# A change to a kernel

A Trainium2 kernel in raw Bass. Each change is traced through the code before it is run; then its result is given, and at the end why.

## The inputs

From the reference program:

~~~python
kernel_name = 'mk_sandwich_d2_jaxref_r8_c09c84'
~~~

The reference program's inputs, by name, type and shape:

~~~text
L0_attn_x: float32 [16, 512, 128]
L0_attn_w_qkv: float32 [3072, 128]
L0_attn_w_out: float32 [128, 1024]
L0_ffn_centroids: float32 [8, 128]
L0_ffn_ln_g: float32 [128]
L0_ffn_ln_b: float32 [128]
L0_ffn_w1: float32 [8, 128, 512]
L0_ffn_b1: float32 [8, 512]
L0_ffn_w2: float32 [8, 512, 128]
L0_ffn_b2: float32 [8, 128]
L1_attn_Wqkv: float32 [128, 384]
L1_attn_bqkv: float32 [384]
L1_attn_Wout: float32 [128, 128]
L1_attn_bout: float32 [128]
L1_ffn_W1: float32 [128, 512]
L1_ffn_b1: float32 [512]
L1_ffn_quantum_phases: float32 [512]
L1_ffn_quantum_weights_real: float32 [512]
L1_ffn_quantum_weights_imag: float32 [512]
L1_ffn_W2: float32 [512, 128]
L1_ffn_b2: float32 [128]
~~~

## The kernel

This version passes the check below. Parts that the changes do not touch are left out, as marked.

~~~python
from collections import namedtuple
from contextlib import ExitStack
import numpy as np
import concourse.bass as bass
from concourse import mybir
F32 = mybir.dt.float32
F32R = mybir.dt.float32r
BF16 = mybir.dt.bfloat16
I32 = mybir.dt.int32
ALU = mybir.AluOpType
ACT = mybir.ActivationFunctionType
AX_X = mybir.AxisListType.X
# ... lines 13 to 16 left out
def l0_attention(nc, x_in, w_l0, wo_l0, rope_l0, masks_q, masks_k, ident_in, x1, mean, comb1):
    NB, T, C = x_in.shape
# ... lines 19 to 25 left out
    QD = 32
# ... lines 27 to 29 left out
    SCALE = HD ** -0.5
    x_v = x_in.rearrange("b (t p) c -> b p t c", p=128)
    with ExitStack() as ctx:
        def sb(name, shape, dt=F32):
            return ctx.enter_context(nc.sbuf_tensor("a_" + name, shape, dt))
        def ps(name, shape):
            return ctx.enter_context(nc.psum_tensor("a_" + name, shape, F32))
        def sem(name):
            return ctx.enter_context(nc.semaphore("a_" + name))
# ... lines 39 to 46 left out
        ones = sb("ones", [128, QD])
# ... lines 48 to 78 left out
        proj = [ps(f"proj{k}", [128, HALF]) for k in range(2)]
        s_ps = [ps(f"s{k}", [128, HALF]) for k in range(2)]
        t_ps = [ps(f"t{k}", [128, HALF]) for k in range(2)]
        o_ps = ps("o", [128, HALF])
        y_ps = ps("y", [128, HALF])
# ... lines 84 to 151 left out
        def due(s, at, before, left):
            return (s - at) % PAIRS == 0 and before >= at and left + at >= PAIRS
        def batch_of(b, s, at):
            return b + (s - at) // PAIRS
        def program(engine, step):
# ... lines 157 to 159 left out
            with engine.Fori(1, NB // 2 - 1) as i:
# ... lines 161 to 201 left out
        def _(pool):
            nc.gpsimd.memset(neg_half[:], -0.5).then_inc(const_set, 1)
            nc.gpsimd.memset(ones[:], 1.0).then_inc(const_set, 1)
# ... lines 205 to 239 left out
        def _(act):
# ... lines 241 to 274 left out
            def exponentials(m, sm):
                if sm % 2 == 0 and not (isinstance(m, int) and m < 4):
                    act.wait_ge(av_done, m - 2)
                for h in range(2):
# ... lines 279 to 281 left out
                    for c in range(2):
                        rows = slice(64 * c, 64 * c + 64)
                        nc.scalar.activation(dst[rows, :, 64 * c:64 * c + HB], src[rows], ACT.Exp,
                                             scale=SCALE).then_inc(exp_done, 1)
# ... lines 286 to 308 left out
        def _(dve):
# ... lines 310 to 321 left out
            def normalised(b):
                dve.wait_ge(comb_ready, b + 1)
                for t in range(NT):
                    ins = nc.vector.tensor_scalar(xpre[:, t, :], xpre[:, t, :], mv1[:, t, 0:1], comb[:, t:t + 1],
                                                  ALU.subtract, ALU.mult)
                ins.then_inc(xn_ready, 1)
            def turned_low(b, k):
                dve.wait_ge(xnT_hi_ready, b + 1)
                nc.vector.tensor_tensor(xnT_lo[k][:], turn[:], xnT_hi[k][:], ALU.subtract).then_inc(xnT_ready, 1)
# ... lines 331 to 334 left out
            nc.vector.tensor_tensor(w_lo[:], w_whole, w_hi[:], ALU.subtract).then_inc(w_ready, 1)
# ... lines 336 to 348 left out
            def output(b):
                dve.wait_ge(rstd2_ready, b + 1)
                for t in range(NT):
                    ins = nc.vector.tensor_scalar(ysb[:, t, :], ysb[:, t, :], mv2[:, t, 0:1],
                                                  rstd2[:, t:t + 1], ALU.subtract, ALU.mult)
# ... lines 354 to 422 left out
        def _(pe):
# ... lines 424 to 443 left out
            def rows(quad, chunk):
                for t in range(NT):
                    for half in range(2):
                        ins = nc.tensor.matmul(y_ps[:, t * 128:(t + 1) * 128],
                                               oT[:, 2 * (chunk % 2) + half, t * 128:(t + 1) * 128],
                                               wo_sb[:, 2 * chunk + half, :], start=(chunk, t, half) == (0, 0, 0),
                                               stop=True, skip_group_check=True)
# ... lines 451 to 469 left out
            def mask(bank, table):
                for c in range(2):
                    for h in range(2):
                        rows = slice(HD * h, HD * h + HD)
                        nc.tensor.matmul(bank[h][64 * c:64 * c + 64, 0:NT * HB], identb[rows, HD * h:HD * h + HD],
                                         table[rows, c, :], start=True, stop=True, skip_group_check=True)
# ... lines 476 to 483 left out
            def max_scores(s):
                mask(s_ps, mq)
                for t in range(NT):
                    for c in range(2):
                        at = 128 * t + 64 * c
                        for h in range(2):
                            rows = slice(HD * h, HD * h + HD)
                            ins = nc.tensor.matmul(s_ps[h][64 * c:64 * c + 64, HB * t:HB * (t + 1)],
                                                   qB[s % 2][rows, at:at + 64], kB[s % 2][rows, at:at + HB],
                                                   start=False, stop=True, skip_group_check=True)
                            if t == NT - 1 and c == 1:
                                ins.then_inc(s_done, 1)
            def shifted_scores(s):
                mask(t_ps, mk)
                for t in range(NT):
                    for c in range(2):
                        at = 128 * t + 64 * c
                        width = min(HB, T - at)
                        for h in range(2):
                            rows = slice(HD * h, HD * h + HD)
                            nc.tensor.matmul(t_ps[h][64 * c:64 * c + 64, HB * t:HB * t + width],
                                             kT[s % 4][rows, at:at + 64], qT[s % 4][rows, at:at + width],
                                             start=False, stop=True, skip_group_check=True)
            def shifts(m, s):
                pe.wait_ge(max_done, 2 * m + 2)
                for h in range(2):
                    for t in range(NT):
                        def shift(c, first, width, tile, frm):
                            return nc.tensor.matmul(t_ps[h][64 * c:64 * c + 64, first:first + width],
                                                    nmax[s % 2][:, h, tile:tile + 1].to_broadcast([128, 64]),
                                                    identb[:, frm:frm + width], start=False, stop=True,
                                                    skip_group_check=True)
# ... lines 516 to 520 left out
            def sums(k_p):
                for t in range(NT):
                    for i in range(4):
                        ins = nc.tensor.matmul(o_ps[QD * i:QD * (i + 1), 128 * t:128 * t + widths[t]], ones[:],
                                               pT[k_p][i][:, BAND * t:BAND * t + widths[t]], start=t == 0,
                                               stop=t == NT - 1, skip_group_check=True)
                ins.then_inc(den_done, 1)
            def weighted_values(chunk, k_v, k_p, half):
                for t in range(NT):
                    for i in range(4):
                        col = (4 * chunk + i) * HD + QD * half
                        ins = nc.tensor.matmul(o_ps[QD * i:QD * (i + 1), 128 * t:128 * t + widths[t]],
                                               v_sb[k_v][:, t, col:col + QD],
                                               pT[k_p][i][:, BAND * t:BAND * t + widths[t]], start=t == 0,
                                               stop=t == NT - 1, skip_group_check=True)
# ... lines 536 to 551 left out
                    pe.wait_ge(norm_done, 2 * quad + 2)
                    if chunk == 0 and before >= LAG_ROWS + PAIRS:
                        pe.wait_ge(y_copied, batch_of(b, s, LAG_ROWS))
                    rows(quad, chunk)
                if s % 2 == 1 and alive(LAG_REST, before, left):
                    quad, chunk = quad_of(b, s, LAG_REST)
                    pe.wait_ge(norm_done, 2 * quad + 1)
                    weighted_values(chunk, k if s >= LAG_REST else 1 - k, chunk % 2, 1)
                if formed("v", s, left):
                    bv, kv, nv = v_unit(b, k, s)
                    bank = bank_of(b, k, s, "v", before, left)
                    if s == V_FIRST:
                        pe.wait_ge(xnT_ready, bv + 1)
                    value(kv, nv, bank, scores_next)
                else:
                    scores_next()
                if maxima:
                    max_scores((s - LAG_MAX) % PAIRS)
                if shifted:
                    shifted_scores((s - LAG_EXP) % PAIRS)
                    shifts(n - LAG_EXP, (s - LAG_EXP) % PAIRS)
                if s % 2 == 1 and alive(LAG_SUM, before, left):
                    quad, chunk = quad_of(b, s, LAG_SUM)
                    pe.wait_ge(exp_done, 8 * quad + 8)
                    if before >= LAG_SUM + 2:
                        pe.wait_ge(norm_done, 2 * quad)
                    sums(chunk % 2)
                if s % 2 == 0 and alive(LAG_HEAD, before, left):
                    quad, chunk = quad_of(b, s, LAG_HEAD)
                    pe.wait_ge(rden_done, quad + 1)
                    if chunk == 0:
                        use, _, _ = use_of(b if s >= LAG_HEAD else b - 1, k, V_FIRST - 1, "v", left + s - V_FIRST + 1)
                        pe.wait_ge(copied, use + 1)
                    weighted_values(chunk, k if s >= LAG_HEAD else 1 - k, chunk % 2, 0)
            program(pe, step)
def routing(nc, x1, pos, mean, comb, cent_t, ln_g, ln_b, ident_in, ones_in, before_in, sorted_x):
    _, TILES, C = x1.shape
    E = cent_t.shape[1]
    CAP = TILES * 128 // E
    G4 = 4
    DIGITS = 8
    TIES = 3
    with ExitStack() as ctx:
        def sb(name, shape, dt=F32):
            return ctx.enter_context(nc.sbuf_tensor("b_" + name, shape, dt))
        def ps(name, shape):
            return ctx.enter_context(nc.psum_tensor("b_" + name, shape, F32))
        def sem(name):
            return ctx.enter_context(nc.semaphore("b_" + name))
        cent = sb("cent", [128, E])
        gamma = sb("gamma", [128, 1])
        beta = sb("beta", [128, 1])
        ident = sb("ident", [128, 128])
        ones = sb("ones", [128, 128], BF16)
        before = sb("before", [128, 128], BF16)
        zz = [sb(f"zz{k}", [128, G4, C]) for k in range(2)]
        nT = [sb(f"nT{k}", [128, G4 * 128]) for k in range(2)]
        score = sb("score", [128, E, TILES])
        sign = sb("sign", [128, E, TILES], I32)
        key = sb("key", [128, E, TILES], I32)
        half_i = sb("half_i", [128, E, TILES], I32)
        half_j = sb("half_j", [128, E, TILES], I32)
        hi1 = sb("hi1", [128, E, TILES])
        lo1 = sb("lo1", [128, E, TILES])
        free = sb("free", [128, TILES])
        place = sb("place", [128, TILES])
        a1 = sb("a1", [128, TILES])
        b1 = sb("b1", [128, TILES])
        eq = sb("eq", [128, TILES])
        above = sb("above", [128, TILES])
        above2 = sb("above2", [128, TILES])
        tied = sb("tied", [128, TILES], BF16)
        taken = sb("taken", [128, TILES], BF16)
        run = sb("run", [128, TILES])
        rank = sb("rank", [128, TILES])
        junk = sb("junk", [128, TIES, TILES])
        junk3 = sb("junk3", [128, TIES])
        steps = sb("steps", [128, DIGITS, TIES])
        first = sb("first", [128, TIES])
        base = sb("base", [128, 1])
# ... lines 632 to 638 stand in the diff
        tp = [ps(f"tp{k}", [128, 512]) for k in range(2)]
        sp_ps = [ps(f"sp{k}", [128, 512]) for k in range(2)]
        tot = ps("tot", [128, 512])
        pre_ps = ps("pre", [128, 512])
        all_ps = ps("all", [128, 512])
        loaded = sem("loaded")
        zz_ready = sem("zz_ready")
        zz_turned = sem("zz_turned")
        nT_ready = sem("nT_ready")
        sc_done = sem("sc_done")
# ... lines 649 to 654 stand in the diff
        pos_ready = sem("pos_ready")
# ... lines 656 to 661 stand in the diff
                one(m, m % 2)
            with engine.Fori(2, GROUPS // 2) as i:
                for k in range(2):
                    one(2 * i + k, k)
        def at_least(m, n):
            return not isinstance(m, int) or m >= n
        block = ctx.enter_context(nc.Block())
        @block.sync
        def _(sp):
            sp.dma_start(cent[:], cent_t).then_inc(loaded, 16)
            sp.dma_start(gamma[:], ln_g).then_inc(loaded, 16)
            sp.dma_start(beta[:], ln_b).then_inc(loaded, 16)
            sp.dma_start(ident[:], ident_in).then_inc(loaded, 16)
            sp.dma_start(ones[:], ones_in).then_inc(loaded, 16)
            sp.dma_start(before[:], before_in).then_inc(loaded, 16)
        @block.gpsimd
        def _(pool):
            pool.wait_ge(pos_ready, 1)
            for t in range(TILES):
                pool.indirect_dma_start(out=sorted_x, out_offset=bass.IndirectOffsetOnAxis(ap=pos[:, t:t + 1], axis=0),
                                        in_=x1[:, t, :], in_offset=None).then_inc(scattered, 16)
            pool.wait_ge(scattered, 16 * TILES)
        @block.scalar
        def _(act):
            act.wait_ge(loaded, 16 * NLOADS)
            def one(m, k):
                act.wait_ge(zz_turned, m + 1)
                if at_least(m, 2):
# ... lines 690 to 695 stand in the diff
            def scores(m, k):
                pe.wait_ge(nT_ready, m + 1)
                if at_least(m, 2):
                    pe.wait_ge(sc_kept, m - 1)
                for t in range(G4):
                    ins = nc.tensor.matmul(sp_ps[k][:, t * E:(t + 1) * E], nT[k][:, t * 128:(t + 1) * 128], cent[:],
                                           start=True, stop=True)
                ins.then_inc(sc_done, 1)
            def one(m, k):
                pe.wait_ge(zz_ready, m + 1)
                if at_least(m, 2):
                    pe.wait_ge(nT_ready, m - 1)
                for t in range(G4):
                    ins = nc.tensor.transpose(tp[k][:, t * 128:(t + 1) * 128], zz[k][:, t, :], ident[:])
                ins.then_inc(zz_turned, 1)
                if at_least(m, 1):
# ... lines 712 to 725 stand in the diff
        @block.vector
        def _(dve):
            chained = [0]
            def link(ins):
                chained[0] += 1
                ins.then_inc(chain, 1)
                dve.wait_ge(chain, chained[0])
            link(nc.vector.memset(base[:], 0.0))
            nc.vector.memset(free[:], 1.0)
            nc.vector.memset(place[:], 0.0)
# ... lines 736 to 746 stand in the diff
                                      sp_ps[k][:, 0:G4 * E].rearrange("p (t e) -> p e t", e=E)).then_inc(sc_kept, 1)
            def one(m, k):
                if at_least(m, 2):
                    dve.wait_ge(zz_turned, m - 1)
                for u in range(G4):
                    t = m * G4 + u
                    ins = nc.vector.tensor_scalar(zz[k][:, u, :], x1[:, t, :], mean[:, bass.ds(t, 1)],
                                                  comb[:, bass.ds(t, 1)], ALU.subtract, ALU.mult)
                ins.then_inc(zz_ready, 1)
                if at_least(m, 2):
                    kept(m - 2, k)
            groups(dve, one)
            for m in range(GROUPS - 2, GROUPS):
                kept(m, m % 2)
            dve.wait_ge(sc_kept, GROUPS)
            bits = score[:].bitcast(I32)
            link(nc.vector.tensor_scalar(sign[:], bits, 31, -2 ** 31, ALU.arith_shift_right, ALU.bitwise_or))
            link(nc.vector.tensor_tensor(key[:], bits, sign[:], ALU.bitwise_xor))
            nc.vector.tensor_scalar(half_i[:], key[:], 16, 0xffff, ALU.arith_shift_right, ALU.bitwise_and)
# ... lines 766 to 772 stand in the diff
                    step[0] += 1
                    ins.then_inc(chain, 1)
                    dve.wait_ge(chain, PER * e + done + step[0])
                totals = [0]
# ... lines 777 to 796 stand in the diff
                                                                 float(4 ** d), tries_base[:], ALU.mult, ALU.add)
                            step[0] += 2
                            ins.then_inc(chain, 1)
                            nc.vector.scalar_tensor_tensor(thr[:], digit[:], float(4 ** d), thr[:],
                                                           ALU.mult, ALU.add).then_inc(chain, 1)
                            dve.wait_ge(chain, PER * e + done + step[0] - 1)
                        else:
                            link(nc.vector.scalar_tensor_tensor(thr[:], digit[:], 1.0, thr[:], ALU.mult, ALU.add))
                def ranked(flags_done, n):
                    flags_done.then_inc(tied_ready, 1)
                    dve.wait_ge(rank_ready, n)
                    link(nc.vector.tensor_tensor_scan(run[:], one_col[:], all_ps[:, 0:TILES], 0.0, ALU.mult, ALU.add))
                    link(nc.vector.tensor_tensor(run[:], run[:], all_ps[:, 0:TILES], ALU.subtract))
                    link(nc.vector.tensor_tensor(rank[:], run[:], pre_ps[:, 0:TILES], ALU.add))
                if last:
                    ins = nc.vector.tensor_copy(taken[:], free[:])
                    ranked(ins, 2 * e + 1)
# ... lines 814 to 828 stand in the diff
                    link(nc.vector.tensor_tensor(above[:], above[:], above2[:], ALU.add))
                    link(nc.vector.tensor_tensor(eq[:], eq[:], above[:], ALU.add))
                    ins = nc.vector.tensor_copy(taken[:], eq[:])
                    ranked(ins, 2 * e + 2)
                link(nc.vector.scalar_tensor_tensor(run[:], rank[:], base[:], taken[:], ALU.add, ALU.mult))
                nc.vector.tensor_tensor(place[:], place[:], run[:], ALU.add)
# ... lines 835 to 841 stand in the diff
            nc.vector.tensor_copy(pos[:], place[:]).then_inc(pos_ready, 1)
def expert_ffn(nc, sorted_x, w1_d, b1_d, w2_d, b2_d, ln_g, ln_b, ident_in, sorted_out):
    N, C = sorted_x.shape
    E, _, F = w1_d.shape
    CH = 512
    NT = CH // 128
    NF = F // 128
    U = 4
    TURNS = N // CH // U
    assert N // E == 2 * CH
    x_v = sorted_x.rearrange("(n p t) c -> n p t c", p=128, t=NT)
    o_v = sorted_out.rearrange("(n p t) c -> n p t c", p=128, t=NT)
    with ExitStack() as ctx:
        def sb(name, shape, dt=F32):
            return ctx.enter_context(nc.sbuf_tensor("c_" + name + "_", shape, dt))
        def ps(name, shape):
            return ctx.enter_context(nc.psum_tensor("c_" + name + "_", shape, F32))
        def sem(name):
            return ctx.enter_context(nc.semaphore("c_" + name))
        gamma = sb("gamma", [128, 1])
        beta = sb("beta", [128, 1])
        ident = sb("ident", [128, 128])
        w1 = [sb(f"w1_{k}", [128, F]) for k in range(2)]
        w2 = [sb(f"w2_{k}", [128, NF, C]) for k in range(2)]
        b1 = [sb(f"b1_{k}", [128, NF]) for k in range(2)]
        b2 = [sb(f"b2_{k}", [128, 1]) for k in range(2)]
        xs = [sb(f"xs_{k}", [128, NT, C]) for k in range(U)]
        mv = [sb(f"mv_{k}", [128, NT, 2]) for k in range(U)]
        st = [sb(f"st_{k}", [128, NT, 6]) for k in range(2)]
        rstd = [sb(f"rstd_{k}", [128, NT]) for k in range(U)]
        comb = [sb(f"comb_{k}", [128, NT]) for k in range(U)]
        va = sb("va", [128, NT])
        vb = sb("vb", [128, NT])
        neg_half = sb("neg_half", [128, NT])
        zz = [sb(f"zz_{k}", [128, NT, C]) for k in range(2)]
        z = [sb(f"z_{k}", [128, NT, C]) for k in range(U)]
        hT = [sb(f"hT_{k}", [128, CH]) for k in range(2)]
        gT = [sb(f"gT_{k}", [128, NF, CH]) for k in range(2)]
        yT = sb("yT", [128, CH])
        res = sb("res", [128, NT, C])
        resn = sb("resn", [128, NT, C])
        st2 = sb("st2", [128, NT, 6])
        mv2 = sb("mv2", [128, NT, 2])
        ve2 = sb("ve2", [128, NT])
        rstd2 = sb("rstd2", [128, NT])
        mark = sb("mark", [128, 1])
        in_ps = [ps(f"in_{k}", [128, CH]) for k in range(2)]
        h_ps = [ps(f"h_{k}", [128, CH]) for k in range(2)]
        y_ps = [ps(f"y_{k}", [128, CH]) for k in range(2)]
        back_ps = [ps(f"back_{k}", [128, CH]) for k in range(2)]
        loaded = sem("loaded")
        w_in = [sem(f"w_in{k}") for k in range(2)]
        xs_in = [sem(f"xs_in{k}") for k in range(U)]
        const_set = sem("const_set")
        stat_step = sem("stat_step")
        stats = sem("stats")
        rstd_ready = sem("rstd_ready")
        comb_ready = sem("comb_ready")
        zz_ready = sem("zz_ready")
        turned = sem("turned")
        hT_ready = sem("hT_ready")
        h_done = sem("h_done")
        gelu_done = sem("gelu_done")
        y_done = sem("y_done")
        yT_ready = sem("yT_ready")
        back_done = sem("back_done")
        post_step = sem("post_step")
        var2_ready = sem("var2_ready")
        rstd2_ready = sem("rstd2_ready")
        x2_ready = sem("x2_ready")
        stored = sem("stored")
        def chunks(engine, one):
            for u in range(U):
                one(0, u, u == 0, False)
            with engine.Fori(1, TURNS - 1) as i:
                for u in range(U):
                    one(i, u, False, False)
            for u in range(U):
                one(TURNS - 1, u, False, True)
        block = ctx.enter_context(nc.Block())
        @block.sync
        def _(sp):
            def weights(e, k):
                sp.dma_start(w1[k][:], w1_d[e]).then_inc(w_in[k], 16)
                sp.dma_start(w2[k][:], w2_d[e].rearrange("(f p) c -> p f c", p=128)).then_inc(w_in[k], 16)
                sp.dma_start(b1[k][:], b1_d[e]).then_inc(w_in[k], 16)
# ... lines 928 to 948 left out
            with sp.Fori(0, TURNS - 1) as i:
# ... lines 950 to 953 left out
        def _(pool):
# ... lines 955 to 965 left out
            def one(i, u, first, last):
                c = U * i + u
                if not first:
# ... lines 969 to 974 left out
        def _(act):
            def turn_in(c, k):
                act.wait_ge(turned, c + 1)
                nc.scalar.activation(hT[k % 2][:], in_ps[k % 2][:], ACT.Identity, bias=beta[:],
                                     scale=gamma[:]).then_inc(hT_ready, 1)
            act.wait_ge(loaded, 16 * 3)
            turn_in(0, 0)
            def second(c, u):
                act.wait_ge(y_done, c + 1)
                nc.scalar.activation(yT[:], y_ps[u % 2][:], ACT.Identity, bias=b2[u // 2][:]).then_inc(yT_ready, 1)
            def one(i, u, first, last):
# ... lines 986 to 989 left out
                for f in range(NF):
                    act.wait_ge(h_done, NF * c + f + 1)
                    nc.scalar.activation(gT[u % 2][:, f, :], h_ps[f % 2][:], ACT.Gelu_apprx_tanh,
                                         bias=b1[w][:, f:f + 1]).then_inc(gelu_done, 1)
                    if f == 1 and not first:
# ... lines 995 to 1000 left out
        def _(dve):
# ... lines 1002 to 1017 left out
            def normalised(c, k):
                dve.wait_ge(comb_ready, c + 1)
                for t in range(NT):
                    last = nc.vector.tensor_scalar(zz[k % 2][:, t, :], xs[k][:, t, :], mv[k][:, t, 0:1],
                                                   comb[k][:, t:t + 1], ALU.subtract, ALU.mult)
                last.then_inc(zz_ready, 1)
            def plain(c, k):
                dve.wait_ge(rstd_ready, c + 1)
                for t in range(NT):
                    nc.vector.tensor_scalar(z[k][:, t, :], xs[k][:, t, :], mv[k][:, t, 0:1],
                                            rstd[k][:, t:t + 1], ALU.subtract, ALU.mult)
# ... lines 1029 to 1033 left out
            def link(c, k, ins):
                ins.then_inc(post_step, 1)
                dve.wait_ge(post_step, 5 * c + k)
# ... lines 1037 to 1048 left out
            def output(c, u):
                dve.wait_ge(rstd2_ready, c + 1)
                for t in range(NT):
                    ins = nc.vector.tensor_scalar(resn[:, t, :], res[:, t, :], mv2[:, t, 0:1], rstd2[:, t:t + 1],
                                                  ALU.subtract, ALU.mult)
# ... lines 1054 to 1056 left out
            def one(i, u, first, last):
                c = U * i + u
                if not first:
# ... lines 1060 to 1062 left out
                if not first:
# ... lines 1064 to 1073 left out
        def _(pe):
# ... lines 1075 to 1095 left out
            def one(i, u, first, last):
# ... lines 1097 to 1101 left out
                for f in range(NF):
                    if f >= 2 or not first:
# ... lines 1104 to 1106 left out
                    if f == 1 and not first:
                        second(c - 1, (u - 1) % U)
                    if f == 2 and not first:
# ... lines 1110 to 1115 left out
def l1_attention(nc, x, pos, sorted_rows, mean, rstd, wqk_d, wv_d, bqk_d, bv_d, wo_d, bo_d, rope_d, ident_in):
    _, TILES, C = x.shape
    NT = 4
    T = NT * 128
# ... lines 1120 to 1122 left out
    HP = H // 2
# ... lines 1124 to 1149 left out
    with ExitStack() as ctx:
        def sb(name, shape, dt=F32):
            return ctx.enter_context(nc.sbuf_tensor("d_" + name + "_", shape, dt))
        def ps(name, shape):
            return ctx.enter_context(nc.psum_tensor("d_" + name + "_", shape, F32))
        def sem(name):
            return ctx.enter_context(nc.semaphore("d_" + name))
# ... lines 1157 to 1159 left out
        ones = sb("ones", [2 * HP, T], BF16)
# ... lines 1161 to 1168 left out
        whole = [sb(f"whole{k}", [128, T]) for k in range(2)]
# ... lines 1170 to 1199 left out
        s_ps = [ps(f"s{k}", [128, 2, T]) for k in range(2)]
        t_ps = [ps(f"t{k}", [128, T]) for k in range(3)]
        o_ps = ps("o", [128, T])
# ... lines 1203 to 1242 left out
        def turns(engine, step):
# ... lines 1244 to 1246 left out
            with engine.Fori(1, NB // 2 - 1) as i:
# ... lines 1248 to 1253 left out
        def of(turn, n, at):
            if (n - at) % STEPS:
                return None
            d = (n - at) // STEPS
            e = Turn(turn.n + d, turn.half + (turn.k + d) // 2, (turn.k + d) % 2)
            return None if isinstance(e.n, int) and not 0 <= e.n < NB else e
        def due(uses, n):
            return [what for what, at in uses.items() if (n - at) % STEPS == 0]
# ... lines 1262 to 1264 left out
        for at in range(STAT_IN, STEPS * NB + LAST + 1):
            turn, n = Turn(at // STEPS, 0, 0), at % STEPS
            e = of(turn, n, unit_at(n) - AHEAD)
            if e is not None:
                s_place[unit_at(n), e.n] = len(s_place)
                s_count[unit_at(n), e.n] = max(s_count.values(), default=0) + 2
            for what in due(FOR_DVE, n):
                e = of(turn, n, FOR_DVE[what])
                if e is not None:
                    s_place[what, e.n] = len(s_place)
                    s_count[what, e.n] = max(s_count.values(), default=0) + 1
# ... lines 1276 to 1302 left out
        def _(sp):
# ... lines 1304 to 1307 left out
            for k in range(2):
                sp.dma_start(ks[k][SHIFT:SHIFT + 65:64, :, :], ones[:]).then_inc(stack_set, 16)
# ... lines 1310 to 1326 left out
            def step(turn, n):
                for at, (side, p, slots) in STACK.items():
                    e = of(turn, n, at)
# ... lines 1330 to 1337 left out
        def _(pool):
# ... lines 1339 to 1348 left out
            nc.gpsimd.memset(ones[:], 1.0).then_inc(const_set, 1)
# ... lines 1350 to 1352 left out
            def rope_product(e, c):
                pool.wait_ge(t_read, t_done_by(f"q{c}", e))
                nc.gpsimd.tensor_tensor(prod[:, c, :], prod[:, c, :], rope[:, c, :], ALU.mult).then_inc(roped, 1)
                if c % 2:
                    pool.wait_ge(roped, 4 * e.n + c + 1)
                    nc.gpsimd.tensor_tensor(whole[c // 2][:], prod[:, c - 1, :], prod[:, c, :],
# ... lines 1359 to 1370 left out
            def rests(e, side):
                pool.wait_ge(part1, 2 * e.n + side + 1)
                nc.gpsimd.tensor_tensor(rest[side][:], whole[side][:], part[side][:, 0, :],
                                        ALU.subtract).then_inc(rest_ready, 1)
            def third_parts(e, side):
                pool.wait_ge(part2, 2 * e.n + side + 1)
                nc.gpsimd.tensor_tensor(part[side][:, 2, :], rest[side][:], part[side][:, 1, :],
                                        ALU.subtract).then_inc(part3, 1)
# ... lines 1379 to 1427 left out
        def _(act):
# ... lines 1429 to 1438 left out
            def read(what, e):
                first = isinstance(e.n, int) and e.n < 1
                act.wait_ge(t_formed, t_done_by(what, e))
                bank = t_bank(what, e)
                if what == "turn_in":
                    if not first:
                        act.wait_ge(t_formed, t_done_by("v", earlier(e)))
                    nc.scalar.copy(zT[:], bank[:]).then_inc(t_read, 1)
                if what[0] == "q":
                    c = int(what[1])
                    if c % 2 == 0 and not first:
                        act.wait_ge(whole_ready, 2 * (e.n - 1) + c // 2 + 1)
                    nc.scalar.activation(prod[:, c, :], bank[:], ACT.Identity, bias=bqk[:, c:c + 1]).then_inc(t_read, 1)
                if what == "v":
                    if not first:
# ... lines 1454 to 1457 left out
                if what == "y":
                    if not first:
                        act.wait_ge(yn_ready, 2 * e.n)
                    nc.scalar.copy(yb[:].rearrange("p t c -> p (t c)"), bank[:]).then_inc(t_read, 1)
            def step(turn, n):
# ... lines 1463 to 1477 left out
                for side in range(2):
                    e = of(turn, n, FIRST_PART[side])
                    if e is not None:
# ... lines 1481 to 1483 left out
                        nc.scalar.copy(part[side][:, 0, :], whole[side][:]).then_inc(part1, 1)
# ... lines 1485 to 1490 left out
        def _(dve):
# ... lines 1492 to 1496 left out
            def aggregated(st, mv, ve, step_sem, done, n):
# ... lines 1498 to 1503 left out
                nc.vector.tensor_scalar(ve[:], mv[:, :, 1], 1e-5, None, ALU.add).then_inc(done, 1)
            def normalised(e, half):
# ... lines 1506 to 1509 left out
                for t in range(2 * half, 2 * half + 2):
                    ins = nc.vector.tensor_scalar(zz[:, t, :], x[:, NT * e.n + t, :], mv1[e.k][:, t, 0:1],
                                                  rstd1[e.k][:, t:t + 1], ALU.subtract, ALU.mult)
# ... lines 1513 to 1537 left out
            def output(e, half):
# ... lines 1539 to 1542 left out
                for t in range(2 * half, 2 * half + 2):
                    ins = nc.vector.tensor_scalar(yn[:, t, :], yb[:, t, :], mv2[:, t, 0:1], rstd2[:, t:t + 1],
                                                  ALU.subtract, ALU.mult)
                ins.then_inc(yn_ready, 1)
            def own_steps(turn, n):
# ... lines 1548 to 1561 left out
                for half, at in enumerate((NORM_IN, NORM_IN2)):
                    e = of(turn, n, at)
# ... lines 1564 to 1583 left out
                for half, at in enumerate((NORM_Y, NORM_Y2)):
                    e = of(turn, n, at)
# ... lines 1586 to 1616 left out
        def _(pe):
# ... lines 1618 to 1678 left out
            def weighted(e, g, kt, halves):
# ... lines 1680 to 1685 left out
                for half in halves:
                    cols = slice(half * T // 2, (half + 1) * T // 2)
                    for i in range(GH):
                        ins = nc.tensor.matmul(o_ps[HC * i:HC * (i + 1), cols], v[e.k][:, kt, g * GH + i, :],
                                               pT[kt][i // 2][:, i % 2, cols], start=(kt, half) == (0, 0),
                                               stop=(kt, half) == (NT - 1, 1), skip_group_check=True)
                if halves[-1] == 1:
                    ins.then_inc(av_done, 1)
            def step(turn, n):
# ... lines 1695 to 1721 left out
                for g in range(NG):
                    for at, kt, halves in VALUES:
                        e = of(turn, n, UNITS * g + at)
                        if e is not None:
                            weighted(e, g, kt, halves)
# ... lines 1727 to 1730 left out
def l1_ffn(nc, x, mean, rstd, w1_d, b1_d, phase_d, real_d, imag_d, w2_d, b2_d, ident_in, out):
    _, TILES, C = x.shape
# ... lines 1733 to 1735 left out
    F = w1_d.shape[1]
    NF = F // 128
    U = 2
    TURNS = NCH // U
    INV = 1.0 / (2 * np.pi)
    MAGIC = 1.5 * 2.0 ** 23
    P1 = 6.28125
    P2 = float(np.float32(int((2 * np.pi - P1) * 2 ** 21) / 2 ** 21))
    P3 = float(np.float32(2 * np.pi - P1 - P2))
# ... lines 1745 to 1747 left out
    with ExitStack() as ctx:
        def sb(name, shape, dt=F32):
            return ctx.enter_context(nc.sbuf_tensor("e_" + name + "_", shape, dt))
        def ps(name, shape):
            return ctx.enter_context(nc.psum_tensor("e_" + name + "_", shape, F32))
        def sem(name):
            return ctx.enter_context(nc.semaphore("e_" + name))
        w1 = sb("w1", [128, F])
        w2 = sb("w2", [128, NF, C])
        b1 = sb("b1", [128, NF])
# ... lines 1758 to 1767 left out
        whole = sb("whole", [128, NF])
# ... lines 1769 to 1791 left out
        in_ps = ps("in", [128, CH])
        h_ps = [ps(f"h{k}", [128, CH]) for k in range(NF)]
        y_ps = [ps(f"y{k}", [128, CH]) for k in range(U)]
        loaded = sem("loaded")
        const_set = sem("const_set")
        chain = sem("chain")
# ... lines 1798 to 1818 left out
        def chunks(engine, one):
            for c in range(2 * U):
                one(c, c // U, c % U, c, NCH - c)
            with engine.Fori(2, TURNS - 1) as i:
# ... lines 1823 to 1828 left out
        def _(sp):
            for dst, src in ((ident, ident_in), (w1, w1_d), (phase, phase_d), (b1, b1_d), (real, real_d), (imag, imag_d),
                             (b2, b2_d), (w2, w2_d.rearrange("(f p) c -> p f c", p=128))):
                sp.dma_start(dst[:], src).then_inc(loaded, 16)
            with sp.Fori(0, TURNS) as i:
# ... lines 1834 to 1866 left out
        def _(act):
            act.wait_ge(angles, 1)
            nc.scalar.activation(sine[:], theta[:], ACT.Sin, scale=TURN)
            nc.scalar.activation(cosine[:], quarter[:], ACT.Sin, scale=TURN).then_inc(sines, 1)
# ... lines 1871 to 1873 left out
            def rows(c, k):
# ... lines 1875 to 1877 left out
                for t in range(NT):
                    ins = nc.scalar.activation(yn[k][:, t, :], y_ps[k][:, t * C:(t + 1) * C], ACT.Identity,
                                               bias=shift2[k][:, t:t + 1], scale=rstd2[k][:, t:t + 1])
# ... lines 1881 to 1883 left out
            def angle(c, f):
                act.wait_ge(h_done, NF * c + f + 1)
                nc.scalar.activation(turns[f][:], h_ps[f][:], ACT.Identity, bias=offset[:, f:f + 1],
                                     scale=0.1 * INV).then_inc(turns_ready, 1)
            def sin(c, f):
                act.wait_ge(frac_ready, NF * c + f + 1)
                nc.scalar.activation(sn[f % 2][:], frac[f % 2][:], ACT.Sin, scale=TURN).then_inc(sin_ready, 1)
            def relu(c, k, f):
# ... lines 1892 to 1894 left out
                nc.scalar.activation(gT[k][:, f, :], pre[f % 2][:], ACT.Relu, bias=b1[:, f:f + 1]).then_inc(relu_done, 1)
# ... lines 1896 to 1917 left out
        def _(dve):
            chained = [0]
            def link(ins):
                chained[0] += 1
                ins.then_inc(chain, 1)
                dve.wait_ge(chain, chained[0])
            def normalised(c, k):
                if not (isinstance(c, int) and c < U):
                    dve.wait_ge(turned, c - 1)
                for t in range(NT):
                    n = NT * c + t
                    ins = nc.vector.tensor_scalar(zz[k][:, t, :], x[:, n, :], mean[:, bass.ds(n, 1)],
                                                  rstd[:, bass.ds(n, 1)], ALU.subtract, ALU.mult)
# ... lines 1931 to 1935 left out
            link(nc.vector.tensor_scalar(kk[:], kk[:], MAGIC, None, ALU.subtract))
# ... lines 1937 to 1940 left out
            link(nc.vector.tensor_scalar(kk[:], red[1][:], MAGIC, MAGIC, ALU.add, ALU.subtract))
            link(nc.vector.tensor_tensor(theta[:], red[1][:], kk[:], ALU.subtract))
            link(nc.vector.tensor_scalar(quarter[:], theta[:], 0.25, None, ALU.add))
            link(nc.vector.tensor_scalar(whole[:], quarter[:], MAGIC, MAGIC, ALU.add, ALU.subtract))
            nc.vector.tensor_tensor(quarter[:], quarter[:], whole[:], ALU.subtract).then_inc(angles, 1)
# ... lines 1946 to 1950 left out
            nc.vector.scalar_tensor_tensor(offset[:], b1[:], 0.1 * INV, theta[:], ALU.mult, ALU.add).then_inc(factors, 1)
# ... lines 1952 to 1967 left out
            def fraction(c, f):
                k = f % 2
                dve.wait_ge(turns_ready, NF * c + f + 1)
                nc.vector.tensor_scalar(near[k][:], turns[f][:], MAGIC, MAGIC, ALU.add,
                                        ALU.subtract).then_inc(near_ready, 1)
                dve.wait_ge(near_ready, NF * c + f + 1)
                nc.vector.tensor_tensor(frac[k][:], turns[f][:], near[k][:], ALU.subtract).then_inc(frac_ready, 1)
# ... lines 1975 to 1995 left out
        def _(pe):
# ... lines 1997 to 2013 left out
            def second(c, k, f):
# ... lines 2015 to 2019 left out
                for t in range(NT):
                    ins = nc.tensor.matmul(y_ps[k][:, t * C:(t + 1) * C], gT[k][:, f, t * 128:(t + 1) * 128],
                                           w2[:, f, :], start=False, stop=True, skip_group_check=True)
# ... lines 2023 to 2036 left out
def program(nc, a, out, B, T, C):
    TILES = B * T // 128
    sorted_x = nc.dram_tensor("sorted_x", (B * T, C), F32).ap()
    sorted_x2 = nc.dram_tensor("sorted_x2", (B * T, C), F32).ap()
    with ExitStack() as ctx:
# ... lines 2042 to 2048 left out
        routing(nc, x, pos, mean, comb, a["centroids"], a["ln_g"], a["ln_b"], a["ident"], a["ones"], a["before"], sorted_x)
# ... lines 2050 to 2072 left out
def l1_constants(T, heads, head_dim):
# ... lines 2074 to 2078 left out
    scale = head_dim ** -0.5
    return np.stack([cos2 * scale, sin2 * scale, cos2, sin2], axis=1).astype(np.float32)
# ... lines 2081 to 2093 left out
def kernel(L0_attn_x, L0_attn_w_qkv, L0_attn_w_out, L0_ffn_centroids, L0_ffn_ln_g, L0_ffn_ln_b, L0_ffn_w1, L0_ffn_b1,
# ... lines 2095 to 2108 left out
    B, T, C = x.shape
# ... lines 2110 to 2112 left out
    give("ones", np.ones((128, 128), bf))
    give("before", np.triu(np.ones((128, 128)), 1).astype(bf))
# ... lines 2115 to 2120 left out
    E, _, F = np.asarray(L0_ffn_w1).shape
# ... lines 2122 to 2125 left out
    give("e_b1", np.asarray(L0_ffn_b1).reshape(E, F // 128, 128).transpose(0, 2, 1))
    give("e_w2", np.asarray(L0_ffn_w2))
    give("e_b2", np.asarray(L0_ffn_b2).reshape(E, C, 1))
# ... lines 2129 to 2146 left out
~~~

## The check

Each version is built for the chip and then run in the instruction-level simulator with its race detector on. The run must end, and the outputs must be finite and agree with the reference within bounds. A version can fail by a data race, a semaphore race, a deadlock, NaN or inf, wrong values, a read of memory that it has not written, or a refusal by the build. The simulator fills memory that was never written with NaN and refuses most reads of bytes that still belong to an earlier tile.

## Change 1, to the kernel above

~~~diff
--- before.py
+++ after.py
@@ -632,7 +632,11 @@
         thr = [sb(f"thr{k}", [128, 1]) for k in range(2)]
         tries = sb("tries", [128, TIES])
         tries_base = sb("tries_base", [128, TIES])
-        count = sb("count", [128, TIES], BF16)
+        count = sb("count", [128, TIES - 1], BF16)
+        signs = sb("signs", [128, 1], BF16)
+        junk_s = sb("junk_s", [128, TILES])
+        minus_half = sb("minus_half", [128, 128], BF16)
+        halves = sb("halves", [128, 1], BF16)
         digit = sb("digit", [128, 1])
         need = [sb(f"need{k}", [128, 1]) for k in range(3)]
         one_col = sb("one_col", [128, TILES])
@@ -649,6 +653,8 @@
         sc_kept = sem("sc_kept")
         chain = sem("chain")
         cnt_ready = sem("cnt_ready")
+        signs_ready = sem("signs_ready")
+        set_ready = sem("set_ready")
         tot_ready = sem("tot_ready")
         tied_ready = sem("tied_ready")
         rank_ready = sem("rank_ready")
@@ -656,6 +662,8 @@
         scattered = sem("scattered")
         NLOADS = 6
         CNT = 2 * DIGITS + 2
+        PER = 6 * DIGITS + 14
+        DONE = 5
         GROUPS = TILES // G4
         def groups(engine, one):
             for m in range(4):
@@ -690,6 +698,17 @@
                     act.wait_ge(sc_done, m - 1)
                 nc.scalar.activation(nT[k][:], tp[k][:], ACT.Identity, bias=beta[:], scale=gamma[:]).then_inc(nT_ready, 1)
             groups(act, one)
+            def signed(values, e, n, link):
+                act.wait_ge(chain, PER * e + DONE + link)
+                with nc.allow_low_precision(reason="whole numbers up to 64"):
+                    nc.scalar.activation(junk_s[:], values, ACT.Sign, bias=tries[:, TIES - 1:TIES], scale=-1.0,
+                                         accum_out=signs[:]).then_inc(signs_ready, 1)
+                act.wait_ge(signs_ready, 2 * DIGITS * e + n + 1)
+            with act.Fori(0, E - 1) as e:
+                for d in range(DIGITS):
+                    signed(a1[:], e, d, 1 + 3 * d if d else 2)
+                for d in range(DIGITS):
+                    signed(b1[:], e, DIGITS + d, 3 * (DIGITS + 1 + d) if d else 3 * DIGITS + 4)
         @block.tensor
         def _(pe):
             pe.wait_ge(loaded, 16 * NLOADS)
@@ -712,14 +731,27 @@
                     scores(m - 1, 1 - k)
             groups(pe, one)
             scores(GROUPS - 1, 1)
+            pe.wait_ge(set_ready, 1)
             def ranks(flags, n):
                 pe.wait_ge(tied_ready, n)
                 nc.tensor.matmul(pre_ps[:, 0:TILES], before[:], flags[:], start=True, stop=True)
                 nc.tensor.matmul(all_ps[:, 0:TILES], ones[:], flags[:], start=True, stop=True).then_inc(rank_ready, 1)
             with pe.Fori(0, E - 1) as e:
                 for n in range(CNT):
-                    pe.wait_ge(cnt_ready, CNT * e + n + 1)
-                    nc.tensor.matmul(tot[:, 0:TIES], ones[:], count[:], start=True, stop=True).then_inc(tot_ready, 1)
+                    at = 4 * (n % 2)
+                    if n % (DIGITS + 1) < DIGITS:
+                        nc.tensor.matmul(tot[:, at + 2:at + 3], ones[:], halves[:], start=True, stop=True,
+                                         skip_group_check=True)
+                        pe.wait_ge(cnt_ready, CNT * e + n + 1)
+                        nc.tensor.matmul(tot[:, at:at + 2], ones[:], count[:], start=True, stop=True,
+                                         skip_group_check=True)
+                        pe.wait_ge(signs_ready, 2 * DIGITS * e + n - n // (DIGITS + 1) + 1)
+                        nc.tensor.matmul(tot[:, at + 2:at + 3], minus_half[:], signs[:], start=False, stop=True,
+                                         skip_group_check=True).then_inc(tot_ready, 1)
+                    else:
+                        pe.wait_ge(cnt_ready, CNT * e + n + 1)
+                        nc.tensor.matmul(tot[:, at:at + 2], ones[:], count[:], start=True, stop=True,
+                                         skip_group_check=True).then_inc(tot_ready, 1)
                 ranks(tied, 2 * e + 1)
                 ranks(taken, 2 * e + 2)
             ranks(taken, 2 * (E - 1) + 1)
@@ -736,11 +768,14 @@
             nc.vector.memset(one_col[:], 1.0)
             nc.vector.memset(need[0][:], float(CAP))
             nc.vector.memset(count[:], 0.0)
+            nc.vector.memset(halves[:], TILES / 2.0)
             for d in range(DIGITS):
                 for k in range(TIES):
-                    nc.vector.memset(steps[:, d, k:k + 1], float((k + 1) * 4 ** d))
+                    nc.vector.memset(steps[:, d, k:k + 1], (k + 1) * 4.0 ** d - (0.5 if k == TIES - 1 else 0.0))
             for k in range(TIES):
-                nc.vector.memset(first[:, k:k + 1], float((k + 1) * 4 ** (DIGITS - 1) + 1))
+                nc.vector.memset(first[:, k:k + 1],
+                                 (k + 1) * 4.0 ** (DIGITS - 1) + (0.5 if k == TIES - 1 else 1.0))
+            nc.vector.memset(minus_half[:], -0.5).then_inc(set_ready, 1)
             def kept(m, k):
                 dve.wait_ge(sc_done, m + 1)
                 nc.vector.tensor_copy(score[:, :, bass.ds(m * G4, G4)],
@@ -766,7 +801,8 @@
             link(nc.vector.tensor_scalar(half_j[:], key[:], 0xffff, None, ALU.bitwise_and))
             nc.vector.tensor_scalar(hi1[:], half_i[:], 1.0, None, ALU.add)
             link(nc.vector.tensor_scalar(lo1[:], half_j[:], 1.0, None, ALU.add))
-            done = chained[0]
+            assert chained[0] == DONE
+            done = DONE
             def expert(e, last):
                 step = [0]
                 def link(ins):
@@ -777,20 +813,21 @@
                 def total(ins):
                     totals[0] += 1
                     ins.then_inc(cnt_ready, 1)
-                    return lambda: dve.wait_ge(tot_ready, CNT * e + totals[0])
+                    at = 4 * ((totals[0] - 1) % 2)
+                    return at, lambda: dve.wait_ge(tot_ready, CNT * e + totals[0])
                 def search(values, needed, thr):
                     nc.vector.memset(thr[:], 1.0)
                     link(nc.vector.tensor_copy(tries[:], first[:]))
                     for d in reversed(range(DIGITS)):
-                        for k in range(TIES):
+                        for k in range(TIES - 1):
                             ins = nc.vector.tensor_scalar(junk[:, k, :], values, tries[:, k:k + 1], None, ALU.is_ge,
                                                           ALU.add, accum_out=count[:, k:k + 1])
-                        wait_total = total(ins)
+                        at, wait_total = total(ins)
                         dve.wait_ge(chain, PER * e + done + step[0])
                         if d:
                             nc.vector.tensor_scalar(tries_base[:], steps[:, d - 1, :], thr[:], None, ALU.add)
                         wait_total()
-                        link(nc.vector.tensor_scalar(junk3[:], tot[:, 0:TIES], needed[:], None, ALU.is_ge,
+                        link(nc.vector.tensor_scalar(junk3[:], tot[:, at:at + TIES], needed[:], None, ALU.is_ge,
                                                      ALU.add, accum_out=digit[:]))
                         if d:
                             ins = nc.vector.scalar_tensor_tensor(tries[:], digit[:].to_broadcast([128, TIES]),
@@ -814,15 +851,17 @@
                 else:
                     link(nc.vector.tensor_tensor(a1[:], hi1[:, e, :], free[:], ALU.mult))
                     search(a1[:], need[0], thr[0])
-                    total(nc.vector.tensor_scalar(above[:], a1[:], thr[0][:], None, ALU.is_gt, ALU.add,
-                                                  accum_out=count[:, 0:1]))()
+                    at, wait_total = total(nc.vector.tensor_scalar(above[:], a1[:], thr[0][:], None, ALU.is_gt, ALU.add,
+                                                                   accum_out=count[:, 0:1]))
+                    wait_total()
                     nc.vector.tensor_scalar(eq[:], a1[:], thr[0][:], None, ALU.is_equal)
-                    link(nc.vector.tensor_tensor(need[1][:], need[0][:], tot[:, 0:1], ALU.subtract))
+                    link(nc.vector.tensor_tensor(need[1][:], need[0][:], tot[:, at:at + 1], ALU.subtract))
                     link(nc.vector.tensor_tensor(b1[:], eq[:], lo1[:, e, :], ALU.mult))
                     search(b1[:], need[1], thr[1])
-                    total(nc.vector.tensor_scalar(above2[:], b1[:], thr[1][:], None, ALU.is_gt, ALU.add,
-                                                  accum_out=count[:, 0:1]))()
-                    nc.vector.tensor_tensor(need[2][:], need[1][:], tot[:, 0:1], ALU.subtract)
+                    at, wait_total = total(nc.vector.tensor_scalar(above2[:], b1[:], thr[1][:], None, ALU.is_gt, ALU.add,
+                                                                   accum_out=count[:, 0:1]))
+                    wait_total()
+                    nc.vector.tensor_tensor(need[2][:], need[1][:], tot[:, at:at + 1], ALU.subtract)
                     ins = nc.vector.tensor_scalar(tied[:], b1[:], thr[1][:], None, ALU.is_equal)
                     ranked(ins, 2 * e + 1)
                     link(nc.vector.scalar_tensor_tensor(eq[:], rank[:], need[2][:], tied[:], ALU.is_lt, ALU.mult))
@@ -835,7 +874,6 @@
                 nc.vector.tensor_tensor(free[:], free[:], taken[:], ALU.subtract)
                 link(nc.vector.tensor_scalar(base[:], base[:], float(CAP), None, ALU.add))
                 assert last or (step[0] == PER and totals[0] == CNT)
-            PER = 6 * DIGITS + 14
             with dve.Fori(0, E - 1) as e:
                 expert(e, False)
             expert(E - 1, True)
~~~

### Trace

1. Hunks in order.
- Buffers: `count` shrinks to [128, 2]. New are `signs` and `halves` ([128,1] BF16), `junk_s` [128,TILES] and `minus_half` [128,128] BF16.
- Semaphores: `signs_ready`, `set_ready`. `PER` moves up and `DONE = 5` is new.
- ACT: `signed`, 16 calls per expert, reads `a1`/`b1` and `tries[:, 2:3]` and writes `junk_s`, `signs`.
- PE: waits `set_ready`. Each search total becomes three matmuls into bank `tot` at column `at = 4 * (n % 2)`; the two other totals per expert use one matmul.
- DVE constants: `halves`, `minus_half`, and third columns of `steps`/`first` shifted by 0.5.
- DVE expert: two counted columns, and reads of `tot` at `at`.

2. Arithmetic of the sign count. Sign(-value + try) sums over a partition to below minus above. With TILES entries and no equality, above = TILES/2 - sum/2. Values are integers. The try is t - 0.5: `first` gives 3*4^7 + 0.5, which is thr 1 plus 3*4^7 minus 0.5, and `steps` subtracts the same half. So the intended total is ones·halves + minus_half·signs. Whole numbers up to 64 are exact in BF16, as are the halves.

3. Do ACT's `chain` waits reach the right links? In an expert, `a1` is link 1 and the `tries` copy is 2. Digit 0 waits for 2. Digit 0's `junk3` is 3 and the new `tries` is 4, which equals 1 + 3*1. A middle trip, d = 4, waits for 13: 2 + 3*3 = 11, then 12 and 13. The last digit adds two, so search one ends at 25, need[1] is 26, b1 27, the tries copy 28 = 3*8 + 4. Next is 30 = 3*(8+1+1). The 5 before the loop is asserted, and expert 1 begins at PER + 5. These close.

4. Counting on PE: n = 0..7 and 9..16 take the three-matmul branch. For n = 9 the wait is 16e + 9 - 1 + 1 = 16e + 9, ACT's ninth sign; n = 16 gives 16e + 16. n = 8 and 17 take the else branch. CNT = 18 is even, so parity restarts with each expert and matches DVE's `at`.

5. Overwriting of `signs`, `tries`, `count`. ACT's next sign waits for the DVE link after `tot_ready`, which follows the sign matmul. DVE rewrites `tries` only after the same `tot_ready`. `count` likewise. ACT waits on its own `signs_ready` before the next write of `junk_s`. `minus_half` and `halves` are written on DVE before `set_ready`, the last memset carrying the increment; the Trainium skill calls the DVE queue strict FIFO. No fault here.

6. Does the third column really accumulate? Issue order for n = 0, at = 0:
 - `tot[:, 2:3]` from `halves`, start=True
 - `tot[:, 0:2]` from `count`, start=True
 - `tot[:, 2:3]` from `signs`, start=False.
All are in one bank, over 128 partitions. The Trainium skill's page on PSUM says a first_mm matmul clears the written bits of the whole 2 KiB bank on the quadrants it writes, whichever columns it covers. Matmul one sets the bit of column 2. Matmul two clears it, leaving data 4096 (64 × 64) there with the bit clear. Matmul three finds the bit clear and overwrites. Column 2 therefore ends as -0.5·sum of signs = true count - 4096, with TILES 64 as the 64 in `reason` suggests. `skip_group_check=True` keeps the group check from objecting. The kernel's `rows`, with start only at (0,0,0), depends on the same clearing.

7. A second question at the same place: matmul `halves` of n + 1 is issued with no wait after the sign matmul of n, while DVE, freed by `tot_ready`, reads `tot[:, at:at + TIES]` in the same bank. Bytes differ (columns 6 against 0..2), but the Trainium skill says a collision is by bank and quadrant. Nothing orders the two. The write is one column wide and issues immediately, while DVE must first see the semaphore, so overlap in time is uncertain; whether the detector goes by bank or bytes is not printed.

8. Effect of step 6 on the search. `digit` counts columns with total >= need. For the first expert need = CAP = 8192/E. The third test passes only if the true count reaches CAP + 4096. Where the right digit is 3, the result falls to 2, and later digits cannot make it up: each is again mostly capped at 2. Float keys of ordinary magnitude have runs of 3 in their upper base-4 digits (0x3f8x is 0,3,3,3,2,...), so this is met in the first search. `thr[0]` then lies far too low.

9. Follow it on. `above` = a1 > thr[0] counts more than CAP. need[1] = CAP - above becomes negative; need[2] stays so, and `rank + base`... correction: the test is `rank < need[2]`, times `tied`, so no tied entry is added, yet all of `above` is taken. `taken` holds more than CAP tokens, ranked 0 upward, while `base` advances by CAP only. The next expert's places begin at CAP and coincide with places already given.

10. TILES*128 tokens are scattered into as many rows of `sorted_x`. With coincident places some rows get no write at all. `sorted_x` is an internal `nc.dram_tensor` whose only printed writer is the indirect scatter. `expert_ffn` loads all N rows through `x_v`. The unwritten rows are NaN in the simulator, and the loads through `x_v` read them. Even without that, tokens go to wrong experts and lose rows to others, so finite results would be wrong.

11. Weighing. Deadlock is excluded by steps 3 to 4. The certain fault is the cleared bit in step 6: column 2 loses its offset on every schedule. Its first visible consequence is expected to be NaN from rows of `sorted_x` never scattered; plain wrong values is the near alternative, and the unordered bank access of step 7 a possible earlier stop. Forecast: failure, most likely with NaN on the way.

Verdict before the run: it produces NaN or inf (chance of passing: 8 in 100).

### Result

The version failed with a data race.

~~~text
PsumBankConflict: PSUM bank conflict (core 0): DVE READ(b_tot) and the earlier PE WRITE(b_tot) both use PSUM bank 4, partitions 0-31, and nothing orders them: the earlier instruction is PE instruction #12868 and engine DVE is only synchronized with PE instructions through #12867.
Prior Instruction I-9987 :  PE Matmult out=[dt.float32@b_tot_set+6:[[512, 128], [1, 1]]] in=[dt.bfloat16@b_halves_set:[[1, 128], [1, 1]], dt.bfloat16@b_ones_set:[[128, 128], [1, 128]]] start_tensor_calc=True stop_tensor_calc=True tile_size=(128, 128) tile_position=(0, 0) 
Current Instruction I-10406 : DVE TensorScalarPtr wait:S[b_tot_ready]>=R[DVE_tmp_10403] out=[dt.float32@b_junk3_set:[[3, 128], [1, 3]], dt.float32@b_digit_set:[[1, 128], [1, 1]]] in=[dt.float32@b_tot_set:[[512, 128], [1, 3]], dt.float32@b_need0_set:[[1, 128], [1, 1]]] op0=AluOpType.is_ge reverse0=False op1=AluOpType.add reverse1=False apply_transpose=False is_tensor_scalar_addr=False is_scalar_tensor_tensor=False is_tensor_tensor_scan=False negate_second_output=False  update:S[b_chain]++1
~~~

## Trying a fix

Step 7 found it: #12868, the next round's `halves` matmul into `b_tot` column 6, precedes its `cnt_ready` wait, while DVE's `junk3` read has synchronized only through #12867. The repair issues it after that wait and the `count` matmul, start=False, which also mends step 6's cleared bit.

~~~diff
--- before.py
+++ after.py
@@ -741,8 +741,8 @@
                     at = 4 * (n % 2)
                     if n % (DIGITS + 1) < DIGITS:
-                        nc.tensor.matmul(tot[:, at + 2:at + 3], ones[:], halves[:], start=True, stop=True,
-                                         skip_group_check=True)
                         pe.wait_ge(cnt_ready, CNT * e + n + 1)
                         nc.tensor.matmul(tot[:, at:at + 2], ones[:], count[:], start=True, stop=True,
+                                         skip_group_check=True)
+                        nc.tensor.matmul(tot[:, at + 2:at + 3], ones[:], halves[:], start=False, stop=True,
                                          skip_group_check=True)
                         pe.wait_ge(signs_ready, 2 * DIGITS * e + n - n // (DIGITS + 1) + 1)
~~~

DVE raises `cnt_ready` for the next round only after the linked read of `tot`, so every PE write to the bank follows that read. The `count` matmul clears the bank's bits; `halves` overwrites column 2 and sets its bit; `signs` then adds. The counts of all semaphores stay the same. What remains is risk in what the early stop hid: the values from the Sign activation with its BF16 accumulator output, and ACT's later waits on `chain`. A pass is likely. Chance of passing: 85 in 100.

The patched version passed the check.

The passing run confirms both mends together: the `halves` matmul moved behind `cnt_ready`, and its start=False. Neither was tested alone, and the patched version was not run on a chip. The patch cures the fault, giving up only the early issue of `halves`; ACT's sign count stays. "only after the linked read of `tot`" is false for `need[2]`: that read has no link, and the later `cnt_ready` follows it in DVE's order.

## Why change 1 failed

PSUM accesses of two engines must be ordered per bank and 32-partition quadrant, whichever columns they touch; the message applies that rule. Before the change every search total was one matmul behind `pe.wait_ge(cnt_ready, ...)`, an increment that DVE makes after its previous read of `tot`. That wait kept PE out of the bank during the read.

On a chip an overlap would raise `PSUM_COLLISION` and mostly corrupt the read. Whether these two overlap in time was not run.

The trace in hindsight. Step 7 found the pair, then left it open with "whether the detector goes by bank or bytes is not printed". The message answers it: the detector goes by bank and needs only an absent order. Step 11 then called it "a possible earlier stop" and ranked it below NaN, treating uncertain overlap as uncertain detection. The fault shows at the first total, before any scatter.

Step 6's second fault follows from the PSUM rule it cites, but the failing run stopped before showing it. The patched version removes it. Steps 8 to 10, down to NaN, were not run. Step 8 takes its digits from 0x3f8x, but `key` is `bits` xor `sign`, which flips the top bit of a positive score: the digits are those of 0xbf8x, 2,3,3,3,2, and the run of 3 stays.

To carry over. When a matmul is moved ahead of the wait that used to guard its PSUM tile, check whether another engine may still read or write any column of that bank in the same 32-partition quadrants; disjoint columns give no protection. A second `start=True` in that bank and those quadrants must also be checked against the open group.
